# A change to a kernel

A Trainium2 kernel in raw Bass. Each change is traced through the code before it is run; then its result is given, and at the end why.

## The inputs

From the reference program:

~~~python
kernel_name = 'mk_xattn_ffn_d1_seqx_r4_b780c4'
~~~

The reference program's inputs, by name, type and shape:

~~~text
x: float32 [1, 2048, 256]
ctx_1024: float32 [1, 1601, 256]
L0_xattn_Wq: float32 [256, 256]
L0_xattn_bq: float32 [256]
L0_xattn_Wk: float32 [256, 256]
L0_xattn_bk: float32 [256]
L0_xattn_Wv: float32 [256, 256]
L0_xattn_bv: float32 [256]
L0_xattn_Wo: float32 [256, 256]
L0_xattn_bo: float32 [256]
L0_ffn_w1: float32 [1024, 256]
L0_ffn_b1: float32 [1024]
L0_ffn_w2: float32 [256, 1024]
L0_ffn_b2: float32 [256]
~~~

## The kernel

This version passes the check below. Parts that the changes do not touch are left out, as marked.

~~~python
from contextlib import ExitStack
import numpy as np
import concourse.bass as bass
from concourse import mybir
F32 = mybir.dt.float32
BF16 = mybir.dt.bfloat16
F32R = mybir.dt.float32r
ALU = mybir.AluOpType
ACT = mybir.ActivationFunctionType
AX = mybir.AxisListType
P = 128
D = 256
DC = D // P
T = 2048
S = 1601
F = 1024
FB = F // P
BANK = 512
# ... lines 19 to 21 left out
PAIRS = TILES // 2
SB = -(-S // P)
S_LAST = S - (SB - 1) * P
SC = -(-S // BANK)
S_EVEN = S + S % 2
WIDTH = S // SC - S // SC % 2
CHUNKS = [(c * WIDTH, WIDTH if c < SC - 1 else S - c * WIDTH) for c in range(SC)]
QUADS = [(g, min(g + 4, SB)) for g in range(0, SB, 4)]
NT = len(QUADS)
DV = D + 1
SCALE = float(D) ** -0.5
EPS = 1e-5
LOWEST = -3.4028234e38
MAGIC = 12582912.0
# ... lines 36 to 42 stand in the diff
LAST_ROUND = PAIRS + 2
class Count:
    def __init__(self, per_round):
        self.per_round, self.before, self.loop = per_round, 0, None
    def next(self):
        n = self.before
        self.before += 1
        return n if self.loop is None else (self.loop - LOOP[0]) * self.per_round + n
# ... lines 51 to 55 left out
        self.before = self.entry + self.per_round * (LOOP[1] - LOOP[0])
def rounds(engine, do_round, counts=()):
# ... lines 58 to 67 left out
def build(nc, x, ctx, Wq, bq, Wk, bk, Wv, bv, Wo, bo, w1, b1, w2, b2, out):
    x_rows = x.rearrange("a t d -> (a t) d")
    out_rows = out.rearrange("a t d -> (a t) d")
    ctx_rows = ctx.rearrange("a s d -> (a s) d")
    with ExitStack() as stack:
        def sb(name, shape, dt=F32):
            return stack.enter_context(nc.sbuf_tensor(name, shape, dt))
        def sem(name):
            return stack.enter_context(nc.semaphore(name))
        score = [stack.enter_context(nc.psum_tensor(f"score{c}", [P, BANK], F32)) for c in range(SC)]
        turn = [stack.enter_context(nc.psum_tensor(f"turn{c}", [P, BANK], F32)) for c in range(2)]
        result = [stack.enter_context(nc.psum_tensor(f"result{c}", [P, BANK], F32)) for c in range(2)]
        prep = turn + result
        with ExitStack() as early:
            def early_sb(name, shape, dt=F32):
                return early.enter_context(nc.sbuf_tensor(name, shape, dt))
            w1_sb = early_sb("w1_sb", [P, FB, D])
            w2_sb = early_sb("w2_sb", [P, DC, F])
            W_rows = {n: early_sb(f"w_{n}", [P, DC, D]) for n in "qkvo"}
            ctx_high = early_sb("ctx_high", [P, DC, S_EVEN], F32R)
        y2 = sb("y2", [P, 2, F])
        g_usual = sb("g", [P, 2, F])
        g_last = sb("g_last", [P, 2, F])
        y1, o_sb, x2_kept, x2b = (sb(n, [P, 2, D]) for n in ("y1", "o_sb", "x2_kept", "x2b"))
        y2T = sb("y2T", [P, FB, 2 * P], BF16)
# ... lines 93 to 100 stand in the diff
        w2T = sb("w2T", [P, FB, D], BF16)
        bq_col, bk_col, bv_col = (sb(n, [P, DC]) for n in ("bq_col", "bk_col", "bv_col"))
        bo_bc = sb("bo_bc", [P, D])
        bvo_bc = sb("bvo_bc", [P, D])
        b1_bc = sb("b1_bc", [P, F])
        b2_bc = sb("b2_bc", [P, D])
        ident = sb("ident", [P, P])
        ones = sb("ones", [P, P])
        wsum = sb("wsum", [P, 2])
        wmean = sb("wmean", [P, 2])
        winv = sb("winv", [P, 2])
        minus_half = sb("minus_half", [P, 2])
        minus_one = sb("minus_one", [P, 2])
        magic_col = sb("magic_col", [P, 1])
# ... lines 115 to 130 stand in the diff
        s_sb = sb("s_sb", [P, 2, S])
        cand = sb("cand", [P, 2, CAND])
# ... lines 133 to 137 left out
        doubt_row = sb("doubt_row", [P, P])
        doubtful = sb("doubtful", [1, 2], mybir.dt.int32)
        s_left = sb("s_left", [P, S])
        best_of_all = sb("best_of_all", [P, 8])
        neg_max = sb("neg_max", [P, 2])
        e_all = sb("e_all", [P, 2, S])
        pT = sb("pT", [P, SB * P])
        inv_sum = sb("inv_sum", [P, 2])
        x_res = sb("x_res", [P, 2, D])
        x2 = sb("x2", [P, 2, D])
# ... lines 148 to 151 left out
        row1 = sb("row1", [P, ROW1, 2])
        g_sq = sb("g_sq", [P, F], BF16)
# ... lines 154 to 200 stand in the diff
        def taken_out(j, u):
            left = PAIRS - 1 - j if isinstance(j, int) else PAIRS
            return j * RESULTS + (7 if left == 0 else 13 if left == 1 else 10) + u
        waits_passed = {"pool": sem("pool_waits_passed"), "dve": sem("dve_waits_passed")}
        def wait_apart(engine, semaphore, value):
            engine.wait_ge(semaphore, value)
            if not isinstance(value, int):
                engine.sem_inc(waits_passed["pool" if engine.engine == nc.gpsimd.engine else "dve"], 1)
        block = stack.enter_context(nc.Block())
        @block.sync
# ... lines 211 to 227 stand in the diff
            sp.dma_start(w2_sb[:, :, :], w2.rearrange("(c p) f -> p c f", p=P)).then_inc(wff_in, 16)
            for u in range(2):
                sp.dma_start(x_res[:, u, :], x_rows[u * P:(u + 1) * P, :]).then_inc(x_res_in[u], 16)
            def load_x(j):
                for u in range(2):
                    sp.wait_ge(xn_ready, j * 2 + u - 1)
                    sp.dma_start(x_in[:, u, :], x_rows[bass.ds((j * 2 + u) * P, P), :]).then_inc(x_in_done, 16)
            def load_residual(t, u):
                sp.wait_ge(x2_step, (t - 2) * X2S + 2)
                sp.dma_start(x_res[:, u, :], x_rows[bass.ds(t * P, P), :]).then_inc(x_res_in[u], 16)
# ... lines 238 to 252 left out
        def _(pool):
# ... lines 254 to 311 left out
            def row_scales_2(j):
# ... lines 313 to 316 left out
                def step(ins):
                    ins.then_inc(row2_step, 1)
# ... lines 319 to 321 left out
                step(pool.tensor_scalar(mean_sq, g_ssq[:, :], 1.0 / F, EPS, ALU.mult, ALU.add))
                step(pool.tensor_tensor(r, mean_sq, minus_half[:, :], ALU.pow))
                step(pool.tensor_tensor(z, r, g_max[:, :], ALU.mult))
                step(pool.tensor_scalar(step_size, z, 1e-5, 1.0 / 127.0, ALU.max, ALU.mult))
                step(pool.tensor_tensor(inverse, step_size, minus_one[:, :], ALU.pow))
# ... lines 327 to 347 stand in the diff
                if 1 <= stage and stage + 1 < PAIRS:
                    split_queries(r + 1)
# ... lines 350 to 356 stand in the diff
                    quantise_1(r - 1)
# ... lines 358 to 370 left out
        def _(act):
            def taken(n, dst, src, **how):
                act.wait_ge(prep_ready, n + 1)
                act.activation(dst, src, ACT.Identity, **how).then_inc(prep_taken, 1)
            def bank(n):
                return prep[n % 4]
            def copy_scores(t, u, c):
# ... lines 378 to 434 stand in the diff
                k = turns.before % 2
                act.wait_ge(turned, turns.next() + 1)
                src = turn[k][0:dst.shape[0], 0:cols]
                if parts > 1:
                    src = src.rearrange("p (b n) -> p b n", b=parts)
                if bias is None:
                    act.activation(dst, src, ACT.Copy).then_inc(turn_taken, 1)
                else:
                    act.activation(dst, src, ACT.Identity, bias=bias).then_inc(turn_taken, 1)
            def take_weights(q):
                lo, hi = QUADS[q]
                rows = P if hi < SB else S_LAST
                take_turn(pT[0:rows, lo * P:hi * P], (hi - lo) * P)
            def do_round(r, stage):
                if 1 <= stage < PAIRS:
                    act.wait_ge(p_ready, r * 2)
# ... lines 451 to 468 stand in the diff
                if stage >= 2:
# ... lines 470 to 472 left out
                    for u in range(2):
# ... lines 474 to 476 left out
                        act.activation(g_sq[:, :], g_of(stage - 2)[:, u, :], ACT.Square,
                                       accum_out=g_ssq[:, u:u + 1]).then_inc(g_sq_ready, 1)
# ... lines 479 to 492 left out
                if stage >= 2:
                    act.wait_ge(row2_step, (r - 1) * ROW2)
                    for u in range(2):
                        act.activation(y2[:, u, :], g_of(stage - 2)[:, u, :], ACT.Identity, scale=row2[:, 5, u:u + 1],
                                       bias=magic_col[:, 0:1]).then_inc(y2_ready, 1)
                    for u in range(2):
                        for h in range(2):
# ... lines 500 to 505 stand in the diff
            def ln1_part_stats(j):
# ... lines 507 to 513 left out
            def candidates(t, u, part=0, parts=1):
                if part == 0:
                    wait_apart(dve, s_copied, (t + 1) * SC)
# ... lines 517 to 623 left out
            def hidden(j):
                dve.wait_ge(row1_step, (j + 1) * ROW1)
                for u in range(2):
                    for h in range(2):
                        bank, _ = take_result()
                        dve.scalar_tensor_tensor(g_of(j)[:, u, h * BANK:(h + 1) * BANK], bank[:, :], row1[:, 6, u:u + 1],
                                                 b1_bc[:, h * BANK:(h + 1) * BANK], ALU.mult,
                                                 ALU.add).then_inc(result_taken, 1)
            def gelu_max(j, u):
                dve.wait_ge(g_ready, j * 2 + u + 1)
                dve.tensor_reduce(g_max[:, u:u + 1], g_of(j)[:, u, :], AX.X, ALU.max,
                                  apply_absolute_value=True).then_inc(g_max_ready, 1)
            def output(j, u):
# ... lines 637 to 640 left out
                dve.scalar_tensor_tensor(o_sb[:, u, :], bank[:, 0:D], row2[:, 6, u:u + 1],
# ... lines 642 to 695 stand in the diff
                    best_8(r * 2, 0, 0)
# ... lines 697 to 767 left out
        def _(pe):
# ... lines 769 to 787 stand in the diff
                for k, (src, at) in enumerate(blocks):
# ... lines 789 to 811 stand in the diff
                if u or not isinstance(t, int) or t > 0:
                    pe.wait_ge(s_copied, (t - 1) * SC + c + 1)
                qs, cols = slice(u * P, (u + 1) * P), slice(at, at + n)
# ... lines 815 to 881 stand in the diff
                    ins = product_of_parts(bank[0:rows, at:at + D],
# ... lines 883 to 896 stand in the diff
                k, first = turns.before % 2, turns.loop is None and turns.before < 2
                n = turns.next()
                if not first:
                    pe.wait_ge(turn_taken, n - 1)
                return turn[k]
            def result_bank():
                k, first = results.before % 2, results.loop is None and results.before < 2
# ... lines 904 to 923 left out
            def turn_y2(u, h):
                bank = turn_bank()
                for k in range(4):
                    ins = pe.transpose(bank[:, k * P:(k + 1) * P], y2[:, u, (h * 4 + k) * P:(h * 4 + k + 1) * P],
                                       ident[:, :])
                ins.then_inc(turned, 1)
            def turn_pair(src):
                bank = turn_bank()
                for c in range(DC):
                    for u in range(2):
# ... lines 934 to 949 stand in the diff
                    for c in range(DC):
                        ins = pe.matmul(bank[:, :], y1T[:, c, u * P:(u + 1) * P],
                                        w1T[:, c, h * BANK:(h + 1) * BANK], start=(c == 0), stop=(c == DC - 1))
                    ins.then_inc(result_ready, 1)
            def do_round(r, stage):
                more, before, late = stage + 1 < PAIRS, 1 <= stage <= PAIRS, stage >= 2
                front = 1 <= stage and more
# ... lines 957 to 990 stand in the diff
                if stage < PAIRS:
                    pe.wait_ge(p_ready, r * 2 + 1)
                    turn_weights(0, 0)
                    landed_0 = turned_so_far()
                    turn_weights(0, 1)
                    landed_1 = turned_so_far()
# ... lines 997 to 1031 left out
                if 1 <= stage < PAIRS:
                    pe.wait_ge(y1_ready, r * 2)
                    turn_pair(y1)
                    y1_landed = turned_so_far()
                if more:
                    scores(r * 2 + 3, 1, 2)
                if 1 <= stage < PAIRS:
                    pe.wait_ge(turn_taken, y1_landed)
                    up(0)
                if more:
# ... lines 1042 to 1047 stand in the diff
def kernel(**inputs):
    from concourse import bacc
# ... lines 1050 to 1060 left out
~~~

## The check

Each version is built for the chip and then run in the instruction-level simulator with its race detector on. The run must end, and the outputs must be finite and agree with the reference within bounds. A version can fail by a data race, a semaphore race, a deadlock, NaN or inf, wrong values, a read of memory that it has not written, or a refusal by the build. The simulator fills memory that was never written with NaN and refuses most reads of bytes that still belong to an earlier tile. The race detector takes semaphore waits and drains, with what follows from them, as order. Queue order serves between TensorE's matmuls and transposes, except in the row-tile case below; on another engine it does not order a compute instruction's write after an earlier compute instruction's read, whatever the distance. It also counts as data races, when nothing orders them, two engines on one PSUM bank and 32-partition quadrant, reads included; two matmuls from different row tiles of one tiling mode into one bank and quadrant; and two Pool instructions in which different Q7 cores both read or both write the same 16 partitions, the cores being counted from each operand's start partition. A wait on an engine's compute instruction covers its earlier compute instructions. Most reads of SBUF or PSUM bytes last written under another tensor's name are refused, padding included.

## Change 1, to the kernel above

~~~diff
--- before.py
+++ after.py
@@ -36,7 +36,9 @@
 PIECE = 50
 PIECES = S // PIECE
 CAND = 8 * PIECES
-TURNS = 1 + 2 + NT + 4 + 1 + NT
+TURNS = 1 + NT + 4 + 1 + NT
+WEIGHT_TURNS = 8
+CTX_PIECE = 4
 RESULTS = 1 + 1 + 2 + 4
 ROW1, ROW2, X2S = 7, 7, 5
 LOOP = (2, PAIRS - 2)
@@ -93,8 +95,11 @@
         y1T = sb("y1T", [P, DC, 2 * P], BF16)
         def g_of(j):
             return g_last if isinstance(j, int) and j == PAIRS - 1 else g_usual
-        WT = {n: sb(f"wt_{n}", [P, DC, D]) for n in "qo"}
-        wk_high, wk_low = (sb(n, [P, DC, D], F32R) for n in ("wk_high", "wk_low"))
+        wo_T = sb("wo_T", [P, DC, D])
+        wq_sum, wq_shift = (sb(n, [P, DC]) for n in ("wq_sum", "wq_shift"))
+        wkq_high, wkq_low = (sb(n, [P, DC, D], F32R) for n in ("wkq_high", "wkq_low"))
+        k_bias = sb("k_bias", [P, DC])
+        abs_spare = sb("abs_spare", [P, FB * D], BF16)
         wvo_high, wvo_low = (sb(n, [P, DC, D], F32R) for n in ("wvo_high", "wvo_low"))
         bv_bc = sb("bv_bc", [P, DC, P])
         w1T = sb("w1T", [P, DC, F], BF16)
@@ -115,16 +120,15 @@
         unmagic_col = sb("unmagic_col", [P, 1])
         ctx_low = sb("ctx_low", [P, DC, S_EVEN], F32R)
         k_high = sb("k_high", [P, DC, S_EVEN], F32R)
+        k_low = sb("k_low", [P, DC, S_EVEN], F32R)
         with nc.sbuf_tensor("ctx_sb", [P, SB, D], F32) as ctx_sb:
             pass
-        k_low = sb("k_low", [P, SB * D], F32R)[:, 0:DC * S_EVEN].rearrange("p (c s) -> p c s", c=DC)
         vo = sb("vo", [P, SB, DV])
         x_in = sb("x_in", [P, 2, D])
         ln1_part = sb("ln1_part", [P, 2, 6])
         ln1_mv = sb("ln1_mv", [P, 2, 2])
         ln1_r = sb("ln1_r", [P, 2, 2])
         xn = sb("xn", [P, 2, D])
-        xnT = sb("xnT", [P, DC, 2 * P])
         q_full = sb("q_full", [P, DC, 2 * P])
         q_high = sb("q_high", [P, DC, 2 * P], F32R)
         q_low = sb("q_low", [P, DC, 2 * P], F32R)
@@ -154,47 +158,51 @@
         g_ssq = sb("g_ssq", [P, 2])
         g_max = sb("g_max", [P, 2])
         row2 = sb("row2", [P, ROW2, 2])
-        wqk_in, wvo_in, wff_in, bqk_in, bias_in = (sem(n) for n in ("wqk_in", "wvo_in", "wff_in", "bqk_in", "bias_in"))
-        ctx_in = [sem("ctx_in_0"), sem("ctx_in_1")]
+        wq_in, wk_in, wvo_in, bqk_in, bias_in = (sem(n) for n in ("wq_in", "wk_in", "wvo_in", "bqk_in", "bias_in"))
+        wff_in = sem("wff_in")
+        ctx_in = [sem(f"ctx_in_{k}") for k in range(-(-SB // CTX_PIECE))]
         x_in_done, stored = sem("x_in_done"), sem("stored")
         x_res_in = [sem("x_res_in_0"), sem("x_res_in_1")]
         bv_spread, doubt_cleared = sem("bv_spread"), sem("doubt_cleared")
         const_ready, ident_ready = sem("const_ready"), sem("ident_ready")
         prep_ready, prep_taken = sem("prep_ready"), sem("prep_taken")
         wsum_ready, ternary_ready, wscale_step = sem("wsum_ready"), sem("ternary_ready"), sem("wscale_step")
+        ternary_step = sem("ternary_step")
         ln1_step, ln1_row, xn_ready, q_high_ready = sem("ln1_step"), sem("ln1_row"), sem("xn_ready"), sem("q_high_ready")
-        wk_low_ready, ctx_low_ready, wvo_low_ready = sem("wk_low_ready"), sem("ctx_low_ready"), sem("wvo_low_ready")
-        k_low_ready, q_low_ready, first_q_ready = sem("k_low_ready"), sem("q_low_ready"), sem("first_q_ready")
+        wq_step, wkq_low_ready = sem("wq_step"), sem("wkq_low_ready")
+        ctx_low_ready, wvo_low_ready = sem("ctx_low_ready"), sem("wvo_low_ready")
+        k_low_ready, q_low_ready = sem("k_low_ready"), sem("q_low_ready")
         s_ready, s_copied, cand_ready, max_ready = sem("s_ready"), sem("s_copied"), sem("cand_ready"), sem("max_ready")
         topk_step, settle_step, general_step = sem("topk_step"), sem("settle_step"), sem("general_step")
         e_ready, masked, p_ready = sem("e_ready"), sem("masked"), sem("p_ready")
-        turned, turn_taken, xn_turned = sem("turned"), sem("turn_taken"), sem("xn_turned")
+        turned, turn_taken = sem("turned"), sem("turn_taken")
         result_ready, result_taken = sem("result_ready"), sem("result_taken")
         x2_step, xb_ready, bo_ready = sem("x2_step"), sem("xb_ready"), sem("bo_ready")
         row1_step, y1_ready, x2b_ready = sem("row1_step"), sem("y1_ready"), sem("x2b_ready")
         x2_kept_ready = sem("x2_kept_ready")
         g_ready, g_sq_ready, g_max_ready = sem("g_ready"), sem("g_sq_ready"), sem("g_max_ready")
         row2_step, y2_ready = sem("row2_step"), sem("y2_ready")
-        JOB_WQK = 0
-        JOB_CTX = JOB_WQK + 2
         NCTX = -(-SB // 2)
-        JOB_Q0 = JOB_CTX + NCTX
-        JOB_K = JOB_Q0 + 2
-        JOB_MEAN = JOB_K + SC * DC
-        JOB_WO = JOB_MEAN + 1
-        JOB_Q1 = JOB_WO + 1
-        JOB_WVO = JOB_Q1 + 2
-        JOB_BVO = JOB_WVO + 1
-        JOB_VO = JOB_BVO + 1
-        JOB_W1 = JOB_VO + NCTX
-        JOB_W2 = JOB_W1 + 4
-        PREPS = JOB_W2 + 4
+        def ctx_jobs(c):
+            first, last = (0 if k < 0 else -(-(CHUNKS[k][0] + CHUNKS[k][1]) // (2 * P)) for k in (c - 1, c))
+            return range(first, last)
+        JOBS = [("wkq", 0), ("k_bias", 0)]
+        for c in range(SC):
+            JOBS += [("ctx", k) for k in ctx_jobs(c)]
+            if c == 1:
+                JOBS += [("q", 0)]
+            JOBS += [("k", c * DC + o) for o in range(DC)]
+        JOBS += [("wo", 0), ("wvo", 0), ("bvo", 0), ("mean", 0), ("q", 1)] + [("vo", k) for k in range(NCTX)]
+        NUMBER = {job: n for n, job in enumerate(JOBS)}
+        PREPS = len(JOBS)
         def taken_before(n):
-            return n - (n > JOB_Q0 + 1) - (n > JOB_MEAN) - (n > JOB_Q1 + 1)
+            return n - (n > NUMBER["mean", 0])
+        def taken_with(kind, k=0):
+            return taken_before(NUMBER[kind, k] + 1)
         def taken_queries(j):
             if isinstance(j, int) and j == 2:
-                return NT + 3 + DC
-            return NT + (2 * NT + 2 + DC) + (j - 3) * TURNS + 3 + DC
+                return NT + WEIGHT_TURNS + 1
+            return NT + WEIGHT_TURNS + 1 + NT + NT + 1 + (j - 3) * TURNS + 1
         def taken_h(j, u):
             last = isinstance(j, int) and j == PAIRS - 1
             return j * RESULTS + (2 if last else 5) + 2 * u
@@ -211,17 +219,16 @@
         def _(sp):
             def w_load(n, W, s):
                 sp.dma_start(W_rows[n][:, :, :], W.rearrange("(c p) d -> p c d", p=P)).then_inc(s, 16)
-            w_load("k", Wk, wqk_in)
-            w_load("q", Wq, wqk_in)
-            full = SB - 1
-            half = full // 2
-            sp.dma_start(ctx_sb[:, 0:half, :],
-                         ctx_rows[0:half * P, :].rearrange("(b p) d -> p b d", p=P)).then_inc(ctx_in[0], 16)
+            w_load("q", Wq, wq_in)
+            w_load("k", Wk, wk_in)
             for u in range(2):
                 sp.dma_start(x_in[:, u, :], x_rows[u * P:(u + 1) * P, :]).then_inc(x_in_done, 16)
-            sp.dma_start(ctx_sb[:, half:full, :],
-                         ctx_rows[half * P:full * P, :].rearrange("(b p) d -> p b d", p=P)).then_inc(ctx_in[1], 16)
-            sp.dma_start(ctx_sb[0:S_LAST, full, :], ctx_rows[full * P:S, :]).then_inc(ctx_in[1], 16)
+            full = SB - 1
+            for k in range(full // CTX_PIECE):
+                lo, hi = k * CTX_PIECE, (k + 1) * CTX_PIECE
+                sp.dma_start(ctx_sb[:, lo:hi, :],
+                             ctx_rows[lo * P:hi * P, :].rearrange("(b p) d -> p b d", p=P)).then_inc(ctx_in[k], 16)
+            sp.dma_start(ctx_sb[0:S_LAST, full, :], ctx_rows[full * P:S, :]).then_inc(ctx_in[full // CTX_PIECE], 16)
             w_load("v", Wv, wvo_in)
             w_load("o", Wo, wvo_in)
             sp.dma_start(w1_sb[:, :, :], w1.rearrange("(b p) d -> p b d", p=P)).then_inc(wff_in, 16)
@@ -327,21 +334,31 @@
                 step(pool.tensor_tensor(sc, inverse, r, ALU.mult))
                 step(pool.tensor_scalar(dq, step_size, wmean[:, 1:2], None, ALU.mult))
             def split_queries(j):
-                pool.wait_ge(q_high_ready, (j + 1) * DC)
+                pool.wait_ge(q_high_ready, j + 1)
                 if isinstance(j, int) and j <= 1:
-                    pool.wait_ge(first_q_ready, (j + 1) * DC)
+                    pool.wait_ge(prep_taken, taken_with("q", j))
                 else:
                     pool.wait_ge(turn_taken, taken_queries(j))
                 pool.tensor_tensor(q_low[:, :, :], q_full[:, :, :], q_high[:, :, :],
                                    ALU.subtract).then_inc(q_low_ready, 1)
+            def ternary(k, w):
+                pool.tensor_scalar(w[:, :, :], w[:, :, :], winv[:, k:k + 1], MAGIC, ALU.mult,
+                                   ALU.add).then_inc(ternary_step, 1)
+                pool.wait_ge(ternary_step, k + 1)
+                pool.tensor_scalar(w[:, :, :], w[:, :, :], MAGIC + 1.0, MAGIC - 1.0, ALU.min,
+                                   ALU.max).then_inc(ternary_ready, 1)
             normalise(0)
             split_queries(0)
+            pool.wait_ge(bias_in, 4 * 16)
+            for c in range(DC):
+                pool.tensor_scalar(bv_bc[:, c, :], ones[:, :], bv_col[:, c:c + 1], None, ALU.mult).then_inc(bv_spread, 1)
             normalise(1)
+            pool.wait_ge(prep_taken, taken_with("bvo"))
+            pool.tensor_tensor(bo_bc[:, :], bo_bc[:, :], bvo_bc[:, :], ALU.add).then_inc(bo_ready, 1)
             split_queries(1)
             pool.wait_ge(wscale_step, 2)
-            pool.wait_ge(bias_in, 4 * 16)
-            pool.wait_ge(prep_taken, taken_before(JOB_BVO + 1))
-            pool.tensor_tensor(bo_bc[:, :], bo_bc[:, :], bvo_bc[:, :], ALU.add).then_inc(bo_ready, 1)
+            ternary(0, w1_sb)
+            ternary(1, w2_sb)
             pool.wait_ge(bo_ready, 1)
             residual(0, 0)
             def do_round(r, stage):
@@ -350,7 +367,8 @@
                 if stage >= 2:
                     move_residual(r - 2)
                 if stage + 2 < PAIRS:
-                    pool.wait_ge(xn_turned, r + 1)
+                    if stage == 0:
+                        pool.wait_ge(prep_taken, taken_with("q", 1))
                     normalise(r + 2)
                 if stage == PAIRS:
                     row_scales_1(r - 1)
@@ -378,57 +396,74 @@
                 at, n = CHUNKS[c]
                 act.wait_ge(s_ready, t * SC + c + 1)
                 act.activation(s_sb[:, u, at:at + n], score[c][:, 0:n], ACT.Copy).then_inc(s_copied, 1)
-            def take_queries(o, src, taken):
-                act.activation(q_high[:, o, :], src, ACT.Identity, bias=bq_col[:, o:o + 1]).then_inc(q_high_ready, 1)
-                act.activation(q_full[:, o, :], src, ACT.Identity, bias=bq_col[:, o:o + 1]).then_inc(taken, 1)
-            for column, b in ((bk_col, bk), (bq_col, bq)):
+            for column, b in ((bq_col, bq), (bk_col, bk)):
                 act.dma_start(column[:, :], b.rearrange("(c p) -> p c", p=P),
                               allow_slow_non_contiguous=True).then_inc(bqk_in, 16)
             act.wait_ge(const_ready, 6)
-            for k, w in enumerate((wk_high, WT["q"])):
-                taken(JOB_WQK + k, w[:, :, :], bank(JOB_WQK + k)[:, :].rearrange("p (c o) -> p c o", c=DC))
-            for k in range(NCTX):
-                n = min(2 * P, S - 2 * k * P)
-                src = bank(JOB_CTX + k)[:, :].rearrange("p (c s) -> p c s", c=DC)[:, :, 0:n]
-                taken(JOB_CTX + k, ctx_high[:, :, 2 * k * P:2 * k * P + n], src)
-            act.wait_ge(bqk_in, 2 * 16)
-            def take_first(n, j):
-                taken(n, xnT[:, :, :], bank(n)[:, :].rearrange("p (c t) -> p c t", c=DC))
-                act.wait_ge(prep_ready, n + 2)
+            n = NUMBER["wkq", 0]
+            taken(n, wkq_high[:, :, :], bank(n)[:, :].rearrange("p (c o) -> p c o", c=DC))
+            n = NUMBER["k_bias", 0]
+            taken(n, k_bias[:, :], bank(n)[:, 0:DC])
+            def take_context(k):
+                at = 2 * k * P
+                n = min(2 * P, S - at)
+                src = bank(NUMBER["ctx", k])[:, :].rearrange("p (c s) -> p c s", c=DC)[:, :, 0:n]
+                taken(NUMBER["ctx", k], ctx_high[:, :, at:at + n], src)
+            def take_keys(c, o):
+                at, n = CHUNKS[c]
+                job = NUMBER["k", c * DC + o]
+                taken(job, k_high[:, o, at:at + n], bank(job)[:, 0:n], bias=k_bias[:, o:o + 1])
+            def high_queries(src):
+                act.activation(q_high[:, :, :], src, ACT.Identity, bias=ones[:, 0:1]).then_inc(q_high_ready, 1)
+            def full_queries(src, taken):
+                act.activation(q_full[:, :, :], src, ACT.Identity, bias=ones[:, 0:1]).then_inc(taken, 1)
+            def take_first(j):
+                n = NUMBER["q", j]
+                src = bank(n)[:, :].rearrange("p (c t) -> p c t", c=DC)
+                act.wait_ge(prep_ready, n + 1)
                 if j:
                     act.wait_ge(q_low_ready, j)
-                for o in range(DC):
-                    take_queries(o, bank(n + 1)[:, o * 2 * P:(o + 1) * 2 * P], first_q_ready)
+                high_queries(src)
+                full_queries(src, prep_taken)
+            def sum_weights(k, w):
+                act.activation(abs_spare[:, :], w[:, :, :].rearrange("p a b -> p (a b)"), ACT.Abs,
+                               accum_out=wsum[:, k:k + 1]).then_inc(wsum_ready, 1)
             def exp_all(t, u):
                 act.wait_ge(max_ready, t + 1)
                 act.activation(e_all[:, u, :], s_sb[:, u, :], ACT.Exp, bias=neg_max[:, u:u + 1],
                                scale=SCALE).then_inc(e_ready, 1)
-            take_first(JOB_Q0, 0)
-            for k in range(SC * DC):
-                (at, n), o = CHUNKS[k // DC], k % DC
-                taken(JOB_K + k, k_high[:, o, at:at + n], bank(JOB_K + k)[:, 0:n], bias=bk_col[:, o:o + 1])
             for c in range(SC):
-                copy_scores(0, 0, c)
+                for k in ctx_jobs(c):
+                    take_context(k)
+                if c == 0:
+                    act.wait_ge(prep_taken, taken_with("k_bias"))
+                if c == 1:
+                    take_first(0)
+                for o in range(DC):
+                    take_keys(c, o)
+                if c:
+                    copy_scores(0, 0, c - 1)
+            copy_scores(0, 0, SC - 1)
+            act.wait_ge(wff_in, 32)
+            sum_weights(0, w1_sb)
+            act.wait_ge(wsum_ready, 1)
+            sum_weights(1, w2_sb)
+            n = NUMBER["wo", 0]
+            taken(n, wo_T[:, :, :], bank(n)[:, :].rearrange("p (c o) -> p c o", c=DC))
+            n = NUMBER["wvo", 0]
+            taken(n, wvo_high[:, :, :], bank(n)[:, :].rearrange("p (c o) -> p c o", c=DC))
+            n = NUMBER["bvo", 0]
+            taken(n, bvo_bc[:, :], bank(n)[:, 0:D])
             for c in range(SC):
                 copy_scores(1, 1, c)
-            taken(JOB_WO, WT["o"][:, :, :], bank(JOB_WO)[:, :].rearrange("p (c o) -> p c o", c=DC))
-            take_first(JOB_Q1, 1)
-            taken(JOB_WVO, wvo_high[:, :, :], bank(JOB_WVO)[:, :].rearrange("p (c o) -> p c o", c=DC))
-            taken(JOB_BVO, bvo_bc[:, :], bank(JOB_BVO)[:, 0:D])
+            exp_all(0, 0)
+            take_first(1)
             for k in range(NCTX):
-                if k == 1:
-                    exp_all(0, 0)
                 nb = min(2, SB - 2 * k)
                 rows = P if 2 * k + nb < SB else S_LAST
-                taken(JOB_VO + k, vo[0:rows, 2 * k:2 * k + nb, 0:D],
-                      bank(JOB_VO + k)[0:rows, 0:nb * D].rearrange("p (b d) -> p b d", b=nb))
-            for k in range(4):
-                b = k % 2 * 4
-                taken(JOB_W1 + k, w1T[:, k // 2, b * P:(b + 4) * P], bank(JOB_W1 + k)[:, :], bias=unmagic_col[:, 0:1])
-            for k in range(4):
-                c, b = k // 2, k % 2 * 4
-                taken(JOB_W2 + k, w2T[:, b:b + 4, c * P:(c + 1) * P],
-                      bank(JOB_W2 + k)[:, :].rearrange("p (b o) -> p b o", b=4), bias=unmagic_col[:, 0:1])
+                n = NUMBER["vo", k]
+                taken(n, vo[0:rows, 2 * k:2 * k + nb, 0:D],
+                      bank(n)[0:rows, 0:nb * D].rearrange("p (b d) -> p b d", b=nb))
             exp_all(1, 1)
             turns = Count(TURNS)
             def take_turn(dst, cols, parts=1, bias=None):
@@ -451,18 +486,17 @@
                     for c in range(SC):
                         copy_scores(r * 2 + 1, 1, c)
                 if 1 <= stage and stage + 1 < PAIRS:
-                    take_turn(xnT[:, :, :], 2 * D, DC)
+                    k = turns.before % 2
+                    act.wait_ge(turned, turns.next() + 1)
+                    act.wait_ge(q_low_ready, r + 1)
+                    src = turn[k][:, :].rearrange("p (c t) -> p c t", c=DC)
+                    high_queries(src)
+                    full_queries(src, turn_taken)
                 if 1 <= stage <= PAIRS:
                     take_weights(0)
                     take_weights(1)
                 if 1 <= stage < PAIRS:
                     exp_all(r * 2, 0)
-                if 1 <= stage and stage + 1 < PAIRS:
-                    act.wait_ge(q_low_ready, r + 1)
-                    for o in range(DC):
-                        k = turns.before % 2
-                        act.wait_ge(turned, turns.next() + 1)
-                        take_queries(o, turn[k][:, 0:2 * P], turn_taken)
                 if 1 <= stage <= PAIRS:
                     take_weights(2)
                     take_weights(3)
@@ -500,6 +534,13 @@
                             take_turn(y2T[:, h * 4:h * 4 + 4, u * P:(u + 1) * P], BANK, 4, unmagic_col[:, 0:1])
                 if 1 <= stage < PAIRS:
                     take_turn(y1T[:, :, :], 2 * D, DC, unmagic_col[:, 0:1])
+                if stage == 0:
+                    for k in range(4):
+                        b = k % 2 * 4
+                        take_turn(w1T[:, k // 2, b * P:(b + 4) * P], BANK, bias=unmagic_col[:, 0:1])
+                    for k in range(4):
+                        c, b = k // 2, k % 2 * 4
+                        take_turn(w2T[:, b:b + 4, c * P:(c + 1) * P], BANK, 4, unmagic_col[:, 0:1])
             rounds(act, do_round, [turns])
         @block.vector
         def _(dve):
@@ -642,54 +683,56 @@
                                          x2b[:, u, :], ALU.mult, ALU.add).then_inc(result_taken, 1)
             dve.memset(doubt[:, :], 0.0).then_inc(doubt_cleared, 1)
             dve.wait_ge(doubt_cleared, 1)
+            dve.wait_ge(wq_in, 16)
+            dve.tensor_reduce(wq_sum[:, :], W_rows["q"][:, :, :], AX.X, ALU.add).then_inc(wq_step, 1)
+            dve.wait_ge(bqk_in, 2 * 16)
+            dve.wait_ge(wq_step, 1)
+            dve.tensor_tensor(wq_shift[:, :], bq_col[:, :], wq_sum[:, :], ALU.subtract).then_inc(wq_step, 1)
+            dve.wait_ge(wq_step, 2)
+            dve.tensor_scalar(wq_shift[:, :], wq_shift[:, :], 1.0 / D, None, ALU.mult).then_inc(wq_step, 1)
+            dve.wait_ge(wq_step, 3)
+            for o in range(DC):
+                dve.tensor_scalar(W_rows["q"][:, o, :], W_rows["q"][:, o, :], wq_shift[:, o:o + 1], None,
+                                  ALU.add).then_inc(wq_step, 1)
             ln1_part_stats(0)
             ln1_stats(0)
             dve.wait_ge(const_ready, 6)
             for part in (ctx_high, ctx_low):
                 dve.memset(part[:, :, S:S_EVEN].bitcast(F32), 0.0).then_inc(ctx_low_ready, 1)
+            for part in (k_high, k_low):
+                dve.memset(part[:, :, S:S_EVEN].bitcast(F32), 0.0).then_inc(k_low_ready, 1)
             def leave_low(n, low, high, bank, ready):
                 dve.wait_ge(prep_taken, taken_before(n + 1))
                 dve.tensor_tensor(low, bank, high, ALU.subtract).then_inc(ready, 1)
             def two_chunks(n, width=D):
                 return prep[n % 4][:, :].rearrange("p (c o) -> p c o", c=DC)[:, :, 0:width]
-            leave_low(JOB_WQK, wk_low[:, :, :], wk_high[:, :, :], two_chunks(JOB_WQK), wk_low_ready)
-            for k in range(NCTX):
-                at, n = 2 * k * P, min(2 * P, S - 2 * k * P)
-                leave_low(JOB_CTX + k, ctx_low[:, :, at:at + n], ctx_high[:, :, at:at + n],
-                          two_chunks(JOB_CTX + k, n), ctx_low_ready)
-            for part in (k_high, k_low):
-                dve.memset(part[:, :, S:S_EVEN].bitcast(F32), 0.0).then_inc(k_low_ready, 1)
-            dve.wait_ge(bqk_in, 2 * 16)
-            for k in range(SC * DC):
-                (at, n), o = CHUNKS[k // DC], k % DC
-                dve.wait_ge(prep_taken, taken_before(JOB_K + k + 1))
-                dve.scalar_tensor_tensor(k_low[:, o, at:at + n], prep[(JOB_K + k) % 4][:, 0:n], bk_col[:, o:o + 1],
-                                         k_high[:, o, at:at + n], ALU.add, ALU.subtract).then_inc(k_low_ready, 1)
-            dve.wait_ge(bias_in, 4 * 16)
-            for c in range(DC):
-                dve.tensor_scalar(bv_bc[:, c, :], ones[:, :], bv_col[:, c:c + 1], None, ALU.mult).then_inc(bv_spread, 1)
+            n = NUMBER["wkq", 0]
+            leave_low(n, wkq_low[:, :, :], wkq_high[:, :, :], two_chunks(n), wkq_low_ready)
+            dve.wait_ge(prep_taken, taken_with("k_bias"))
+            for c in range(SC):
+                for k in ctx_jobs(c):
+                    at = 2 * k * P
+                    n = min(2 * P, S - at)
+                    leave_low(NUMBER["ctx", k], ctx_low[:, :, at:at + n], ctx_high[:, :, at:at + n],
+                              two_chunks(NUMBER["ctx", k], n), ctx_low_ready)
+                at, n = CHUNKS[c]
+                for o in range(DC):
+                    job = NUMBER["k", c * DC + o]
+                    dve.wait_ge(prep_taken, taken_before(job + 1))
+                    dve.scalar_tensor_tensor(k_low[:, o, at:at + n], prep[job % 4][:, 0:n], k_bias[:, o:o + 1],
+                                             k_high[:, o, at:at + n], ALU.add, ALU.subtract).then_inc(k_low_ready, 1)
             ln1_part_stats(1)
             ln1_stats(1)
-            dve.wait_ge(wff_in, 32)
-            for k, w in enumerate((w1_sb, w2_sb)):
-                dve.tensor_reduce(wsum[:, k:k + 1], w[:, :, :], AX.XY, ALU.add,
-                                  apply_absolute_value=True).then_inc(wsum_ready, 1)
             candidates(0, 0)
             best_8(0, 0, 0)
-            dve.wait_ge(prep_ready, JOB_MEAN + 1)
-            dve.tensor_scalar(wmean[:, :], prep[JOB_MEAN % 4][:, 0:2], 1.0 / (D * F), 1e-5,
+            n = NUMBER["wvo", 0]
+            leave_low(n, wvo_low[:, :, :], wvo_high[:, :, :], two_chunks(n), wvo_low_ready)
+            n = NUMBER["mean", 0]
+            dve.wait_ge(prep_ready, n + 1)
+            dve.tensor_scalar(wmean[:, :], prep[n % 4][:, 0:2], 1.0 / (D * F), 1e-5,
                               ALU.mult, ALU.max).then_inc(wscale_step, 1)
             dve.wait_ge(wscale_step, 1)
             dve.reciprocal(winv[:, :], wmean[:, :]).then_inc(wscale_step, 1)
-            dve.wait_ge(wscale_step, 2)
-            for k, w in enumerate((w1_sb, w2_sb)):
-                dve.tensor_scalar(w[:, :, :], w[:, :, :], winv[:, k:k + 1], MAGIC, ALU.mult,
-                                  ALU.add).then_inc(wscale_step, 1)
-                dve.wait_ge(wscale_step, 3 + k)
-                dve.tensor_scalar(w[:, :, :], w[:, :, :], MAGIC + 1.0, MAGIC - 1.0, ALU.min,
-                                  ALU.max).then_inc(ternary_ready, 1)
-                if k == 0:
-                    leave_low(JOB_WVO, wvo_low[:, :, :], wvo_high[:, :, :], two_chunks(JOB_WVO), wvo_low_ready)
             def do_round(r, stage):
                 attention, x2_now, late = stage < PAIRS, 1 <= stage <= PAIRS, 2 <= stage
                 if 1 <= stage < PAIRS:
@@ -769,19 +812,17 @@
             def prep_bank(n):
                 if n >= 4:
                     pe.wait_ge(prep_taken, taken_before(n - 3))
-                if n - 4 == JOB_WQK:
-                    pe.wait_ge(wk_low_ready, 1)
-                if JOB_CTX <= n - 4 < JOB_Q0:
-                    pe.wait_ge(ctx_low_ready, n - 4 - JOB_CTX + 1 + 2)
-                if n - 4 == JOB_WVO:
-                    pe.wait_ge(wvo_low_ready, 1)
-                if JOB_K <= n - 4 < JOB_MEAN:
-                    pe.wait_ge(k_low_ready, n - 4 - JOB_K + 1 + 2)
-                if n - 4 in (JOB_Q0 + 1, JOB_Q1 + 1):
-                    for q_ready in (q_high_ready, first_q_ready):
-                        pe.wait_ge(q_ready, DC if n - 4 < JOB_Q1 else 2 * DC)
-                if n - 4 == JOB_MEAN:
-                    pe.wait_ge(wscale_step, 1)
+                    kind, k = JOBS[n - 4]
+                    if kind == "wkq":
+                        pe.wait_ge(wkq_low_ready, 1)
+                    if kind == "ctx":
+                        pe.wait_ge(ctx_low_ready, k + 1 + 2)
+                    if kind == "k":
+                        pe.wait_ge(k_low_ready, k + 1 + 2)
+                    if kind == "wvo":
+                        pe.wait_ge(wvo_low_ready, 1)
+                    if kind == "mean":
+                        pe.wait_ge(wscale_step, 1)
                 return prep[n % 4]
             def prep_turn(n, blocks):
                 bank = prep_bank(n)
@@ -789,23 +830,23 @@
                     rows = src.shape[0]
                     ins = pe.transpose(bank[:, at:at + rows], src, ident[0:rows, 0:rows])
                 ins.then_inc(prep_ready, 1)
-            def weights_T(n, name):
-                prep_turn(n, [(W_rows[name][:, o, c * P:(c + 1) * P], c * D + o * P)
-                              for c in range(DC) for o in range(DC)])
             def product_of_parts(out, factors):
                 steps = [(a, b) for ah, al, bh, bl in factors for a, b in ((al, bh), (ah, bl), (ah, bh))]
                 for i, (a, b) in enumerate(steps):
                     ins = pe.matmul(out, a, b, start=(i == 0), stop=(i == len(steps) - 1))
                 return ins
-            def project_keys():
-                for k in range(SC * DC):
-                    (at, n), o = CHUNKS[k // DC], k % DC
-                    n += n % 2
-                    ws, cols = slice(o * P, (o + 1) * P), slice(at, at + n)
-                    bank = prep_bank(JOB_K + k)
+            def project_keys(c):
+                at, n = CHUNKS[c]
+                n += n % 2
+                cols = slice(at, at + n)
+                for o in range(DC):
+                    ws = slice(o * P, (o + 1) * P)
+                    bank = prep_bank(NUMBER["k", c * DC + o])
+                    pe.wait_ge(wkq_low_ready, 1)
+                    pe.wait_ge(ctx_low_ready, ctx_jobs(c).stop + 2)
                     product_of_parts(
-                        bank[:, 0:n], [(wk_high[:, c, ws], wk_low[:, c, ws], ctx_high[:, c, cols], ctx_low[:, c, cols])
-                                       for c in range(DC)]).then_inc(prep_ready, 1)
+                        bank[:, 0:n], [(wkq_high[:, j, ws], wkq_low[:, j, ws], ctx_high[:, j, cols], ctx_low[:, j, cols])
+                                       for j in range(DC)]).then_inc(prep_ready, 1)
             def scores(t, u, c):
                 at, n = CHUNKS[c]
                 n += n % 2
@@ -815,67 +856,72 @@
                 product_of_parts(
                     score[c][:, 0:n], [(q_high[:, k, qs], q_low[:, k, qs], k_high[:, k, cols], k_low[:, k, cols])
                                        for k in range(DC)]).then_inc(s_ready, 1)
-            pe.wait_ge(ident_ready, 2)
-            pe.wait_ge(wqk_in, 32)
-            weights_T(JOB_WQK, "k")
-            weights_T(JOB_WQK + 1, "q")
-            for k in range(NCTX):
-                if k == 0:
-                    pe.wait_ge(ctx_in[0], 16)
-                if k == (SB - 1) // 2 // 2:
-                    pe.wait_ge(ctx_in[1], 32)
+            def turn_context(k):
+                pe.wait_ge(ctx_in[2 * k // CTX_PIECE], 16)
                 blocks = []
                 for b in range(2 * k, min(2 * k + 2, SB)):
                     rows = P if b < SB - 1 else S_LAST
                     blocks += [(ctx_sb[0:rows, b, c * P:(c + 1) * P], c * D + (b - 2 * k) * P) for c in range(DC)]
-                prep_turn(JOB_CTX + k, blocks)
-            def first_queries(n, j):
+                prep_turn(NUMBER["ctx", k], blocks)
+            def first_queries(j):
                 pe.wait_ge(xn_ready, (j + 1) * 2)
-                prep_turn(n, [(xn[:, u, c * P:(c + 1) * P], c * D + u * P) for c in range(DC) for u in range(2)])
-                bank = prep_bank(n + 1)
-                pe.wait_ge(prep_taken, taken_before(n + 1))
-                if j:
-                    pe.sem_inc(xn_turned, 1)
+                prep_turn(NUMBER["q", j], [(xn[:, u, c * P:(c + 1) * P], c * D + u * P)
+                                           for c in range(DC) for u in range(2)])
+            pe.wait_ge(ident_ready, 2)
+            pe.wait_ge(wk_in, 16)
+            pe.wait_ge(wq_step, 3 + DC)
+            bank = prep_bank(NUMBER["wkq", 0])
+            for j in range(DC):
                 for o in range(DC):
-                    for c in range(DC):
-                        ins = pe.matmul(bank[:, o * 2 * P:(o + 1) * 2 * P], WT["q"][:, c, o * P:(o + 1) * P],
-                                        xnT[:, c, :], start=(c == 0), stop=(c == DC - 1))
-                ins.then_inc(prep_ready, 1)
-            first_queries(JOB_Q0, 0)
-            pe.wait_ge(ctx_low_ready, NCTX + 2)
-            project_keys()
-            pe.wait_ge(q_low_ready, 1)
+                    ins = pe.matmul(bank[:, j * D:(j + 1) * D], W_rows["k"][:, o, j * P:(j + 1) * P], W_rows["q"][:, o, :],
+                                    start=(o == 0), stop=(o == DC - 1))
+            ins.then_inc(prep_ready, 1)
+            bank = prep_bank(NUMBER["k_bias", 0])
+            pe.wait_ge(bqk_in, 2 * 16)
+            for j in range(DC):
+                for o in range(DC):
+                    ins = pe.matmul(bank[:, j:j + 1], W_rows["q"][:, o, j * P:(j + 1) * P], bk_col[:, o:o + 1],
+                                    start=(o == 0), stop=(o == DC - 1))
+            ins.then_inc(prep_ready, 1)
+            for c in range(SC):
+                for k in ctx_jobs(c):
+                    turn_context(k)
+                if c == 1:
+                    first_queries(0)
+                project_keys(c)
+                if c == 1:
+                    pe.wait_ge(q_high_ready, 1)
+                    pe.wait_ge(q_low_ready, 1)
+                if c:
+                    pe.wait_ge(k_low_ready, c * DC + 2)
+                    scores(0, 0, c - 1)
             pe.wait_ge(k_low_ready, SC * DC + 2)
-            for c in range(SC):
-                scores(0, 0, c)
+            scores(0, 0, SC - 1)
+            pe.wait_ge(wvo_in, 32)
+            prep_turn(NUMBER["wo", 0], [(W_rows["o"][:, o, c * P:(c + 1) * P], c * D + o * P)
+                                        for c in range(DC) for o in range(DC)])
+            pe.wait_ge(prep_taken, taken_with("wo"))
+            bank = prep_bank(NUMBER["wvo", 0])
+            for i in range(DC):
+                for c in range(DC):
+                    ins = pe.matmul(bank[:, i * D:(i + 1) * D], W_rows["v"][:, c, i * P:(i + 1) * P], wo_T[:, c, :],
+                                    start=(c == 0), stop=(c == DC - 1))
+            ins.then_inc(prep_ready, 1)
+            bank = prep_bank(NUMBER["bvo", 0])
+            pe.wait_ge(bv_spread, DC)
+            for c in range(DC):
+                ins = pe.matmul(bank[:, 0:D], bv_bc[:, c, :], wo_T[:, c, :], start=(c == 0), stop=(c == DC - 1))
+            ins.then_inc(prep_ready, 1)
             pe.wait_ge(wsum_ready, 2)
             pe.wait_ge(const_ready, 6)
-            pe.matmul(prep_bank(JOB_MEAN)[:, 0:2], ones[:, :], wsum[:, :], start=True, stop=True).then_inc(prep_ready, 1)
+            pe.matmul(prep_bank(NUMBER["mean", 0])[:, 0:2], ones[:, :], wsum[:, :], start=True,
+                      stop=True).then_inc(prep_ready, 1)
             for c in range(SC):
                 scores(1, 1, c)
-            pe.wait_ge(wvo_in, 32)
-            weights_T(JOB_WO, "o")
-            first_queries(JOB_Q1, 1)
-            pe.wait_ge(prep_taken, taken_before(JOB_WO + 1))
-            bank = prep_bank(JOB_WVO)
-            for i in range(DC):
-                for c in range(DC):
-                    ins = pe.matmul(bank[:, i * D:(i + 1) * D], W_rows["v"][:, c, i * P:(i + 1) * P], WT["o"][:, c, :],
-                                    start=(c == 0), stop=(c == DC - 1))
-            ins.then_inc(prep_ready, 1)
-            bank = prep_bank(JOB_BVO)
-            pe.wait_ge(bv_spread, DC)
-            for c in range(DC):
-                ins = pe.matmul(bank[:, 0:D], bv_bc[:, c, :], WT["o"][:, c, :], start=(c == 0), stop=(c == DC - 1))
-            ins.then_inc(prep_ready, 1)
-            pe.wait_ge(q_high_ready, 2 * DC)
-            pe.wait_ge(q_low_ready, 2)
-            for c in range(SC):
-                scores(2, 0, c)
-            pe.wait_ge(prep_taken, taken_before(JOB_WVO + 1))
+            first_queries(1)
             pe.wait_ge(wvo_low_ready, 1)
             for k in range(NCTX):
-                bank = prep_bank(JOB_VO + k)
+                bank = prep_bank(NUMBER["vo", k])
                 for b in range(2 * k, min(2 * k + 2, SB)):
                     rows = min(P, S_EVEN - b * P)
                     at, cols = (b - 2 * k) * D, slice(b * P, b * P + rows)
@@ -883,14 +929,10 @@
                                 [(ctx_high[:, c, cols], ctx_low[:, c, cols], wvo_high[:, c, :], wvo_low[:, c, :])
                                  for c in range(DC)])
                 ins.then_inc(prep_ready, 1)
-            pe.wait_ge(ternary_ready, 1)
-            for k in range(4):
-                c, b = k // 2, k % 2 * 4
-                prep_turn(JOB_W1 + k, [(w1_sb[:, b + i, c * P:(c + 1) * P], i * P) for i in range(4)])
-            pe.wait_ge(ternary_ready, 2)
-            for k in range(4):
-                c, b = k // 2, k % 2 * 4
-                prep_turn(JOB_W2 + k, [(w2_sb[:, c, (b + i) * P:(b + i + 1) * P], i * P) for i in range(4)])
+            pe.wait_ge(q_high_ready, 2)
+            pe.wait_ge(q_low_ready, 2)
+            for c in range(SC):
+                scores(2, 0, c)
             pe.wait_ge(prep_taken, taken_before(PREPS))
             turns, results = Count(TURNS), Count(RESULTS)
             def turn_bank():
@@ -934,16 +976,14 @@
                         ins = pe.transpose(bank[:, c * D + u * P:c * D + (u + 1) * P], src[:, u, c * P:(c + 1) * P],
                                            ident[:, :])
                 ins.then_inc(turned, 1)
+            def turn_rows(blocks):
+                bank = turn_bank()
+                for i, src in enumerate(blocks):
+                    ins = pe.transpose(bank[:, i * P:(i + 1) * P], src, ident[:, :])
+                ins.then_inc(turned, 1)
             def turned_so_far():
                 n = turns.before
                 return n if turns.loop is None else (turns.loop - LOOP[0]) * TURNS + n
-            def queries(o, xn_landed):
-                bank = turn_bank()
-                pe.wait_ge(turn_taken, xn_landed)
-                for c in range(DC):
-                    ins = pe.matmul(bank[:, 0:2 * P], WT["q"][:, c, o * P:(o + 1) * P], xnT[:, c, :],
-                                    start=(c == 0), stop=(c == DC - 1))
-                ins.then_inc(turned, 1)
             def up(u):
                 for h in range(2):
                     bank = result_bank()
@@ -957,34 +997,23 @@
                 if front:
                     pe.wait_ge(xn_ready, (r + 2) * 2)
                     turn_pair(xn)
-                    xn_landed = turned_so_far()
                 if before:
                     pe.wait_ge(p_ready, r * 2)
                     turn_weights(1, 0)
                     landed_0 = turned_so_far()
                     turn_weights(1, 1)
                     landed_1 = turned_so_far()
-                if front:
-                    queries(0, xn_landed)
-                if before:
                     bank = result_bank()
                     weighted(bank, 0, landed_0)
-                if front:
-                    queries(1, xn_landed)
-                    pe.sem_inc(xn_turned, 1)
-                    pe.wait_ge(q_high_ready, (r + 1) * DC + 1)
-                if before:
                     turn_weights(1, 2)
                     landed_2 = turned_so_far()
                     weighted(bank, 1, landed_1)
-                if front:
-                    pe.wait_ge(q_high_ready, (r + 2) * DC)
-                if before:
                     turn_weights(1, 3)
                     landed_3 = turned_so_far()
                     weighted(bank, 2, landed_2)
                     weighted(bank, 3, landed_3).then_inc(result_ready, 1)
                 if front:
+                    pe.wait_ge(q_high_ready, r + 2)
                     pe.wait_ge(q_low_ready, r + 2)
                     for c in range(SC):
                         scores(r * 2 + 2, 0, c)
@@ -1042,6 +1071,13 @@
                     scores(r * 2 + 3, 1, 3)
                 if 1 <= stage < PAIRS:
                     up(1)
+                if stage == 0:
+                    pe.wait_ge(ternary_ready, 1)
+                    for k in range(4):
+                        turn_rows([w1_sb[:, k % 2 * 4 + i, k // 2 * P:(k // 2 + 1) * P] for i in range(4)])
+                    pe.wait_ge(ternary_ready, 2)
+                    for k in range(4):
+                        turn_rows([w2_sb[:, k // 2, (k % 2 * 4 + i) * P:(k % 2 * 4 + i + 1) * P] for i in range(4)])
             rounds(pe, do_round, [turns, results])
 _INS = ["x", "ctx_1024", "L0_xattn_Wq", "L0_xattn_bq", "L0_xattn_Wk", "L0_xattn_bk", "L0_xattn_Wv", "L0_xattn_bv",
         "L0_xattn_Wo", "L0_xattn_bo", "L0_ffn_w1", "L0_ffn_b1", "L0_ffn_w2", "L0_ffn_b2"]
~~~

### Trace

1. Hunks in order.
 - Constants: TURNS drops the two query turns; WEIGHT_TURNS and CTX_PIECE are new.
 - Tensors: `wo_T`, `wq_sum`, `wq_shift`, `wkq_high/low`, `k_bias` and `abs_spare` come in. `xnT`, `WT` and `wk_*` go.
 - `k_low` moves ahead of the short-lived `ctx_sb`, so `vo` is now the tensor allocated after it closes.
 - Semaphores: the loads are split, and the prep jobs become a JOBS list.
 - sync: context arrives in four pieces.
 - Pool: takes the ternary work, `bv_bc`, and new waits.
 - ScalarE: new prep order, weight sums through Abs, queries taken from the turned xn with bias `ones`.
 - VectorE: shifts Wq; `leave_low` is interleaved with the keys.
 - PE: product wkq, chunked keys, w1/w2 turned at the end of round 0, no query matmuls.

2. Numbers. S=1601, SB=13, S_LAST=65, SC=4, NT=4, NCTX=7. CHUNKS start at 0, 400, 800, 1200, with widths 400, 400, 400, 401. `ctx_jobs` gives 0-1, 2-3, 4, 5-6. JOBS: wkq 0, k_bias 1, ctx 2-3, k 4-5, ctx 6-7, q0 8, k 9-10, ctx 11, k 12-13, ctx 14-15, k 16-17, wo 18, wvo 19, bvo 20, mean 21, q1 22, vo 23-29. PREPS is 30.

3. Does the algebra hold? The shift is (bq - sum W)/D per output row and the query operand is xn+1. W'(xn+1) = W xn + sum W + (bq - sum W) + shift*sum(xn), and a normalised row sums to about zero, so this is Wxn+bq. `wkq` is Wk^T W'q and the keys contract over its partition dimension. `k_bias` is W'q^T bk. Values agree.

4. Does `wq_step` reach 5? It takes 1, 2, 3, then one per o in DC=2, so 5. PE waits `3 + DC`. `bqk_in` 32 comes before `bq_col` is read. Closed.

5. Prep banks. Job 6 waits ctx_low 3 (two memsets plus ctx0). Job 8 waits k_low 3. Job 20 waits k_low 9 (job 16 is k6). Job 23 waits wvo_low. Job 25 waits prep_taken 21 and `wscale_step` 1, since mean is not taken by ScalarE. Job 26 waits prep_taken 22, q1 included. ScalarE takes jobs in the PE's order, and VectorE reads each bank after prep_taken. No bank has two engines on it at once.

6. Deadlock in the chunk loop? At c=1 PE turns q0 (job 8), then runs jobs 9-10, then waits q_high 1, q_low 1 and k_low 4. ScalarE does ctx2, ctx3, q0, k2, k3, then copies score 0. Pool's split waits prep_taken 9, the q0 take. Nothing points back.

7. Key padding: chunk 3 uses 402 columns, so column 1601 is read. VectorE clears it in both ctx parts and both k parts; the waits `+ 2` count those memsets. Closed.

8. Was dropping `xn_turned` unsafe? In Pool's round, lines 348-349 put `split_queries(r + 1)` before normalise. It waits `turn_taken` at `taken_queries(r+1)`. Round 0 has 4+8=12 turns, so the xn turn of round 1 completes at 13, and taken_queries(2)=4+8+1=13. Round 1 has 1+4+4+1=10, so taken_queries(3)=23. The loop then adds TURNS=14 a round, and bank parity stays even. That wait covers PE's read of xn.

9. Does `high_queries` overwrite q_high under a reader? In prep, q1 waits prep_ready 23, and PE issued scores(1,1) before that transpose. In a round the xn turn follows the previous round's scores, and `q_low_ready, r + 1` covers Pool's read of q_full. The PSUM page of the Trainium skill has PE matmuls starting and completing in program order. Closed.

10. Early region: w1_sb, w2_sb (8192 bytes each) are now read by PE at the end of round 0. `g_usual` covers w2_sb, and `hidden` writes it after `up` results of round 1, later on the PE queue. y2 is first written at stage 2. Closed. The sums precede the ternary writes through wsum, mean and `wscale_step` 2.

11. VectorE's `bias_in` wait is gone, yet `hidden` reads b1_bc. It first waits `row1_step` from Pool, which waited `bias_in` 64. Closed.

12. The allocation. `ctx_sb` is [P,13,256] fp32, 13312 bytes, and its space is released by `pass`. Before, the next tensor was `sb("k_low", [P, SB * D], F32R)`, also exactly 13312 bytes, though only DC*S_EVEN*4 = 12816 were used; the padding kept `vo` off the last 496 bytes. Now `vo`, 13*257*4 = 13364 bytes, starts where ctx_sb starts and covers it all.

13. Who writes vo? ScalarE's `taken(...)` fills columns 0:D only, after PE has read ctx_sb; that part is ordered. Column 256 (`DV = D + 1`) supplies the weight sums. Its writer is not printed. The printed prep code of VectorE, of ScalarE, and of Pool from `normalise(0)` onward has no such write, and PE cannot write SBUF. What is left before the rounds is the omitted Pool setup. `const_ready` 6 fits that: ones, minus_half, minus_one, magic_col and unmagic_col make five, and the vo column would be the sixth.

14. Overlap by bytes: column 256 of block b is at b*1028+1024. For b=0 it is 1024, inside ctx_sb block 1; for b=6, 7192; for b=11, 12332, inside block 12, which holds 65 partitions. Only b=12, at 13360, lies outside. The sync queue issues `sp.dma_start(ctx_sb[:, lo:hi, :], ...)` after the weight and x loads, with no wait on anything from Pool. So a setup memset and the context DMA write the same bytes unordered. Afterwards twelve columns would hold context data, and PE's turn of ctx_sb would also clash with the memset.

15. Forecast. Counts, banks and turn numbers close. The fault expected is the vo ones column written in setup over bytes that the context load also writes. The unordered pair comes before the later read of vo under the wrong name, so a data race should be reported first. The doubt left is that the memset itself is in omitted lines.

Verdict before the run: it fails with a data race (chance of passing: 12 in 100).

### Result

The version failed with a data race.

~~~text
RaceCondition: Single-core race (core 0)
WRITE(ctx_sb) without proper synchronization with prior op WRITE(vo) which is Pool instruction #13, but this WRITE is only synchronized with Pool instructions through #4. The current op is SDMA packets on HWDGE queue of SP (qSPDynamicHW) engines 0,1,2,3,4,5,6,7,8,9,10,11,12,13,14,15 (#4 on engine 0).
Prior Instruction I-210 :  PL Memset out=[dt.float32@vo_set+256:[[3341, 128], [257, 13]]] mode=Const constant=1065353216  update:S[const_ready]++1
Current Instruction I-56 :  SP DMACopy out=[dt.float32@ctx_sb_set:[[3328, 128], [256, 4], [1, 256]]] in=[dt.float32@in_ctx_1024_set:[[256, 128], [32768, 4], [1, 256]]] queue=qSPDynamicHW mode=Copy oob_is_err=True cce_op=AluOpType.bypass single_packet=False ant_dge_precooked=True  update:S[ctx_in_0]+=16
~~~

## Trying a fix

Steps 12 to 14 found this. Pool #13 is the `vo+256` memset, stride 257; the SP `ctx_sb` load is synchronized only through Pool #4. The repair gives `vo` its own bytes and the reused ones to padded `e_all`, first written after every context turn.

~~~diff
--- before.py
+++ after.py
@@ -122,7 +122,8 @@
         k_high = sb("k_high", [P, DC, S_EVEN], F32R)
         k_low = sb("k_low", [P, DC, S_EVEN], F32R)
+        vo = sb("vo", [P, SB, DV])
         with nc.sbuf_tensor("ctx_sb", [P, SB, D], F32) as ctx_sb:
             pass
-        vo = sb("vo", [P, SB, DV])
+        e_all = sb("e_all", [P, SB * D])[:, 0:2 * S].rearrange("p (u s) -> p u s", u=2)
         x_in = sb("x_in", [P, 2, D])
         ln1_part = sb("ln1_part", [P, 2, 6])
@@ -145,5 +146,4 @@
         best_of_all = sb("best_of_all", [P, 8])
         neg_max = sb("neg_max", [P, 2])
-        e_all = sb("e_all", [P, 2, S])
         pT = sb("pT", [P, SB * P])
         inv_sum = sb("inv_sum", [P, 2])
~~~

`vo` no longer shares bytes. ScalarE reaches `exp_all(0, 0)` after `take_context(6)`, whose `prep_ready` wait covers every PE read of `ctx_sb`, and PE waited on each load. Padding `e_all` from 12808 to 13312 bytes keeps `x_in` clear and costs 504 bytes. The risks are an early use of `e_all` in left-out lines, or a second fault hidden by the first; both look less likely than a pass. Chance of passing: 83 in 100.

The patched version passed the check.

The pass confirms that `vo` with its own bytes removes the race and that `e_all` can take the lent ones; the patched version was not run on a chip. It cures the fault and adds no wait. What it gives up is 504 bytes of padding. That `e_all` has no earlier use that clashes was a guess about left-out lines, which the run bears out.

## Why change 1 failed

Two writes to the same bytes with nothing to order them are a race, whatever names the tensors bear; the message and the check give the rule. Before the change, the full 13312 bytes of `k_low` kept `vo` clear of the lent range. By the code a chip is harmed too (not run): with the load last, ones are lost; with the memset last, context values may become 1.0.

The trace in hindsight. The forecast was right, and steps 12 to 14 decided it: the sizes 13312 and 13364, the 496 bytes of old padding, and the column offsets 1024, 7192, 12332 and 13360 recount correctly. Step 5 is too wide in saying that VectorE reads each bank after `prep_taken`: it reads the mean bank after `prep_ready`, which does no harm because ScalarE does not take that bank. Step 13 inferred the memset from left-out Pool setup; the message confirms it, with value 1.0 and `const_ready`. Which five other increments make up the count of 6 stays a guess. Step 14 saw no Pool wait in the printed sync lines; the message does record order with early Pool instructions, which does not reach the memset. Its twelve columns of context data come only if the loads land last, and the column of block 11 is then hit on 65 partitions alone. Its clash of PE's turns with the memset is not shown: PE first waits `ident_ready` 2, and whether that covers the memset lies in left-out Pool lines; from job 6 on, `ctx_low_ready` carries VectorE's wait on `const_ready` 6. The patched version, which changes the allocation alone, passed, so the forecast's closed counts, banks and turn numbers met no objection in the check.

To carry over. When an allocation is moved past a tensor that is opened and closed only to lend its bytes, work out which tensor now lies there, and check its earliest write, setup memsets included, against the loads into the lent bytes and the reads of them.
